# Rescheduling of edge one-hots, degree flag and count transposes, and a single-branch second layer on TensorE

A Trainium2 kernel in raw Bass, reviewed for correctness before it was run.

## The reference

~~~python
import numpy as np
import jax
import jax.numpy as jnp
def _softmax(x, axis=-1):
    return jax.nn.softmax(x, axis=axis)
def _gelu(x):
    return jax.nn.gelu(x, approximate=True)
def _silu(x):
    return jax.nn.silu(x)
def _sigmoid(x):
    return jax.nn.sigmoid(x)
def _layernorm(x, axis=-1, eps=1e-05):
    m = jnp.mean(x, axis=axis, keepdims=True)
    v = jnp.var(x, axis=axis, keepdims=True)
    return (x - m) / jnp.sqrt(v + eps)
def _scatter_add(tgt, idx, src, axis=0):
    return tgt.at[idx].add(src)
def _segment_sum(src, seg, n):
    return jax.ops.segment_sum(src, seg, n)
kernel_name = 'mk_gnn_preln_d2_gnn_r8_d3d61d'
def setup_inputs(seed: int=0):
    np.random.seed(seed)
    _w = jnp.asarray
    def _rec_inputs():
        import jax
        import jax.numpy as jnp
        _gk = jax.random.key(seed)
        x = 0.5 + 0.2886 * jax.random.normal(jax.random.fold_in(_gk, 1), (1250, 1024), jnp.float32)
        src = jax.random.randint(jax.random.fold_in(_gk, 2), (20000,), 0, 1250, jnp.int32)
        dst = jax.random.randint(jax.random.fold_in(_gk, 3), (20000,), 0, 1250, jnp.int32)
        _o = jnp.argsort(dst, stable=True)
        src = src[_o]
        dst = dst[_o]
        edge_weight = jax.random.uniform(jax.random.fold_in(_gk, 12), (20000,), jnp.float32, 0.0, 0.999998)
        return (x, src, dst, edge_weight)
    x, src, dst, edge_weight = _rec_inputs()
    def _L0_gnn_setup():
        import jax, jax.numpy as jnp
        import numpy as np
        N_NODES = 6250
        N_EDGES = 100000
        IN_SIZE = 1024
        EMB = 500
        key = jax.random.key(seed)
        ks = jax.random.split(key, 9)
        x = jax.random.uniform(ks[0], (N_NODES, IN_SIZE), dtype=jnp.float32)
        edge_index = jax.random.randint(ks[1], (2, N_EDGES), 0, N_NODES, dtype=jnp.int32)
        edge_weight = jax.random.uniform(ks[2], (N_EDGES,), dtype=jnp.float32)
        s = 0.05
        wenc = jax.random.normal(ks[3], (EMB, IN_SIZE), dtype=jnp.float32) * s
        benc = jax.random.normal(ks[4], (EMB,), dtype=jnp.float32) * s
        wdec = jax.random.normal(ks[5], (IN_SIZE, EMB), dtype=jnp.float32) * s
        bdec = jax.random.normal(ks[6], (IN_SIZE,), dtype=jnp.float32) * s
        conv_weight = jax.random.normal(ks[7], (EMB, EMB), dtype=jnp.float32) * 0.1
        lin_weight = jax.random.normal(ks[8], (EMB, EMB), dtype=jnp.float32) * 0.1 + jnp.eye(EMB, dtype=jnp.float32)
        return {'x': x, 'edge_index': edge_index, 'edge_weight': edge_weight, 'wenc': wenc, 'benc': benc, 'wdec': wdec, 'bdec': bdec, 'conv_weight': conv_weight, 'lin_weight': lin_weight}
    _L0_gnn_all = _L0_gnn_setup()
    _L0_gnn_in = {k: v for k, v in _L0_gnn_all.items() if k in ('wenc', 'benc', 'wdec', 'bdec', 'conv_weight', 'lin_weight')}
    del _L0_gnn_all
    def _L1_gnn_setup():
        import jax, jax.numpy as jnp
        import numpy as np
        N = 2500
        E = 40000
        D_IN = 1024
        D_OUT = 1024
        key = jax.random.key(seed)
        k1, k2, k3, k4 = jax.random.split(key, 4)
        x = jax.random.normal(k1, (N, D_IN), dtype=jnp.float32)
        edge_index = jax.random.randint(k2, (2, E), 0, N, dtype=jnp.int64)
        W = jax.random.normal(k3, (D_OUT, D_IN), dtype=jnp.float32) * (1.0 / np.sqrt(D_IN))
        b = jax.random.normal(k4, (D_OUT,), dtype=jnp.float32) * 0.01
        return {'x': x, 'edge_index': edge_index, 'W': W, 'b': b}
    _L1_gnn_all = _L1_gnn_setup()
    _L1_gnn_in = {k: v for k, v in _L1_gnn_all.items() if k in ('W', 'b')}
    del _L1_gnn_all
    return {'x': x, 'src': src, 'dst': dst, 'edge_weight': edge_weight, 'L0_gnn_wenc': _L0_gnn_in['wenc'], 'L0_gnn_benc': _L0_gnn_in['benc'], 'L0_gnn_wdec': _L0_gnn_in['wdec'], 'L0_gnn_bdec': _L0_gnn_in['bdec'], 'L0_gnn_conv_weight': _L0_gnn_in['conv_weight'], 'L0_gnn_lin_weight': _L0_gnn_in['lin_weight'], 'L1_gnn_W': _L1_gnn_in['W'], 'L1_gnn_b': _L1_gnn_in['b']}
def reference(x, src, dst, edge_weight, L0_gnn_wenc, L0_gnn_benc, L0_gnn_wdec, L0_gnn_bdec, L0_gnn_conv_weight, L0_gnn_lin_weight, L1_gnn_W, L1_gnn_b):
    import jax
    import jax.numpy as jnp
    def _L0_gnn_ref(x, edge_index, edge_weight, wenc, benc, wdec, bdec, conv_weight, lin_weight):
        import jax, jax.numpy as jnp
        import numpy as np
        N_NODES = 6250
        N_EDGES = 100000
        IN_SIZE = 1024
        EMB = 500
        h = jax.nn.sigmoid(x @ wenc.T + benc)
        h2 = h @ conv_weight
        src, dst = (edge_index[0], edge_index[1])
        msgs = h2[src] * edge_weight[:, None]
        agg = jax.ops.segment_sum(msgs, dst, num_segments=x.shape[0])
        hout = agg + h @ lin_weight.T
        p = hout @ wdec.T + bdec
        return p
    def _L1_gnn_ref(x, edge_index, W, b):
        import jax, jax.numpy as jnp
        import numpy as np
        N = 2500
        E = 40000
        D_IN = 1024
        D_OUT = 1024
        num_nodes = x.shape[0]
        self_idx = jnp.arange(num_nodes, dtype=edge_index.dtype)
        ei = jnp.concatenate([edge_index, jnp.stack([self_idx, self_idx], axis=0)], axis=1)
        row, col = (ei[0], ei[1])
        h = jnp.einsum('nd,od->no', x, W) + b
        deg = jnp.zeros((num_nodes,), dtype=h.dtype).at[row].add(1.0)
        deg_inv_sqrt = deg ** (-0.5)
        norm = deg_inv_sqrt[row] * deg_inv_sqrt[col]
        msg = norm[:, None] * h[col]
        out = jax.ops.segment_sum(msg, row, num_segments=num_nodes)
        return out
    edge_index = jnp.stack([src, dst])
    h = jnp.maximum(_layernorm(x, axis=-1), 0.0)
    x = x + _L0_gnn_ref(h, edge_index, edge_weight, L0_gnn_wenc, L0_gnn_benc, L0_gnn_wdec, L0_gnn_bdec, L0_gnn_conv_weight, L0_gnn_lin_weight)
    h = jnp.maximum(_layernorm(x, axis=-1), 0.0)
    x = x + _L1_gnn_ref(h, edge_index, L1_gnn_W, L1_gnn_b)
    return x
_drawn_inputs = setup_inputs
def setup_inputs(seed=0):
    import zlib
    import numpy as np
    out = dict(_drawn_inputs(seed))
    spreads = {}
    factors = {'L0_gnn_benc': 2.943, 'L0_gnn_bdec': 8.0, 'L1_gnn_b': 64.0}
    for name, (base, spread) in spreads.items():
        noise = np.random.default_rng([zlib.crc32(name.encode()), seed]).standard_normal(out[name].shape)
        drawn = base * np.exp(spread * noise) if base else spread * noise
        out[name] = jnp.asarray(drawn.astype(out[name].dtype))
    for name, factor in factors.items():
        out[name] = (out[name] * factor).astype(out[name].dtype)
    return out
~~~

## The kernel before

This version passed the check below.

Parts that the change does not touch are left out, as marked.

~~~python
from contextlib import ExitStack
import concourse.bass as bass
from concourse import mybir
ALU = mybir.AluOpType
ACT = mybir.ActivationFunctionType
AX = mybir.AxisListType.X
F32 = mybir.dt.float32
F32R = mybir.dt.float32r
F16 = mybir.dt.float16
BF16 = mybir.dt.bfloat16
I32 = mybir.dt.int32
U32 = mybir.dt.uint32
NODES, D, F, EDGES = 1250, 1024, 500, 20000
P = 125
T = NODES // P
KD = D // 128
KF = F // P
W = 25
NW = NODES // W
WC = W * T
WT = P // W
B = 2 * P
NB = NODES // B
BW = B // W
ALIGN = 32
SLOTS = 4
ROW = SLOTS * 128
CH = EDGES // P
RING = 8
UNITS = 13
STG = 4
XBANKS = 6
AFTER = 3
LATE = 3
ZRING = 9
HSCALE = 1024.0
MAGIC = 12582912.0
EPS = 1e-5
KEY, SLO, WHI, WLO = range(4)
def schedule():
    def norms(b):
        return [("stats", 2 * b), ("stats", 2 * b + 1), ("norm", 2 * b), ("norm", 2 * b + 1)]
    steps = norms(0) + [("edges",), ("hot", 0)]
    dense = [("t", 0, q) for q in range(KD // 2)] + norms(1)
    for b in range(1, NB):
        dense += [("t", b, q) for q in range(KD // 2)]
        if b == 1:
            dense += norms(2) + [("cut", "we", k) for k in range(KD)] + norms(3) + norms(4)
        dense += [("e", b - 1, f) for f in range(KF)]
    dense += [("e", NB - 1, f) for f in range(KF)]
    dense += [("load", "wl")]
    dense += [("cut", "wc", k) for k in range(KF)]
    dense += [("g", t) for t in range(T - AFTER)]
    cost = {"stats": 1.2, "norm": 0.4, "cut": 0.6, "t": 0.8, "e": 2.5, "g": 3.0, "load": 0.0}
    total, spent, w = sum(cost[s[0]] for s in dense), 0.0, 0
    for s in dense + [("end",)]:
        while w < NW and (w * total <= spent * NW or s[0] == "end"):
            steps += [("hot", w + 1)] * (w + 1 < NW) + [("win", w)]
            w += 1
        if s[0] != "end":
            steps += [s]
            spent += cost[s[0]]
    steps += [("general",)]
    steps += [("raw", 0)]
    for i in range(AFTER):
        steps += [("cut", "wl", k) for k in range(KF) if k % AFTER == i]
        steps += [("g", T - AFTER + i)]
    for n in range(NB):
        if n:
            steps += [("raw", n)]
        steps += [("unit", n, k) for k in range(T)] + [("s", n)]
        if n == 0:
            steps += [("degrees",)]
    steps += [("counts", 0)]
    steps += [("cut", "wd", k) for k in range(KF)]
    steps += [("c", 0, q) for q in range(3)]
    for t in range(T):
        steps += [("p", t), ("stats1", t)]
        counts = [("counts", t + 1)] + [("c", t + 1, q) for q in range(3)] if t + 1 < T - LATE else []
        steps += counts[:2] + [("norm1", t)] + counts[2:]
        steps += [("h1lo", t)]
    steps += [("load", "w1")]
    for t in range(T - LATE, T):
        steps += [("counts", t)] + [("c", t, q) for q in range(3)]
    steps += [("flag",), ("bias",)]
    for b in range(NB):
        for k in range(1 if b else 0, KD):
            if b == 0 and k >= KD // 2:
                steps += [("cut", "w1", k - KD // 2)]
            steps += [("z", b, k)]
        if b == 0:
            steps += [("cut", "w1", k) for k in range(KD // 2, KD)]
        if b + 1 < NB:
            steps += [("z", b + 1, 0)]
        steps += [("o", 2 * b + j) for j in range(2)]
    return steps
def build(nc, x, rows_src, rows_dst, rows_w, nat_src, nat_dst, nat_w,
          wenc, benc, wdec, bdec, wconv, wlin, w1, b1, out):
    adj = nc.dram_tensor("adj_scratch", (P, NW, 2 * WC), F32).ap()
    x1d = nc.dram_tensor("x1_scratch", (NODES, D), F32).ap()
# ... lines 101 to 103 left out
    STEPS = schedule()
    banks_of = {}
    accs, his, n_bank = {}, {}, 0
    for s in STEPS:
        if s[0] in "tegspczo" or s[0] in ("bias",):
            names = {"s": [(*s, f) for f in range(KF)] if s[0] == "s" else None,
                     "p": [(*s, i) for i in range(2)], "o": [(*s, i) for i in range(2)]}.get(s[0]) or [s]
            for g in names:
                accs[g] = len(accs)
                banks_of[g] = accs[g] % XBANKS
                if s[0] in "tegscz":
                    his[g] = len(his)
    cuts = {s: i for i, s in enumerate([s for s in STEPS if s[0] == "cut"])}
    with ExitStack() as ctx:
        base = (nc.sbuf_base + 31) // 32 * 32
        def at(name, shape, dt, off):
            assert base + off <= nc.sbuf_usable_end
            return nc.alloc_sbuf_tensor_at(name, shape, dt, offset=base + off)
        def sem(name):
            return ctx.enter_context(nc.semaphore(name))
# ... lines 124 to 147 left out
        dis_u = small("dis_u", [P, T], F32)
        dis16 = small("dis16", [P, T, 2], F16)
        csum = small("csum", [P, T], F32)
        cb = small("cb", [P, T], F32)
        degmax = small("degmax", [P, 1], F32)
        flag = small("flag", [1, 1], I32)
        epsc = small("epsc", [P, 1], F32)
        iota128 = small("iota128", [128, 128], F16)
# ... lines 156 to 163 left out
        CST = 20480
        assert top[0] <= CST, top[0]
        R1, R2, R3, R4, R5, R6, R7 = CST, 61440, 93440, 125440, 165440, 181440, 201920
        KEEP = 209920
        h0 = at("h0", [P, T, D], F32, R1)
        we = [at(f"we{i}", [128, KD, F], F32R, R2 + 16000 * i) for i in range(2)]
        h0T = [[at(f"h0T{b}{i}", [128, KD, B], F32R, R3 + 16000 * b + 8000 * i) for i in range(2)] for b in range(2)]
        hT = [at(f"hT{i}", [P, KF, NODES], F32R, R4 + 20000 * i) for i in range(2)]
        wc = [at(f"wc{i}", [P, KF, F], F32R, R5 + 8000 * i) for i in range(2)]
        sig = at("sig", [P, 2, B], F32, KEEP)
        ei = [at(f"ei{i}", [NW, ROW], I32, R4 + 2048 * i) for i in range(2)]
# ... lines 175 to 181 left out
        below = at("below", [NW // 10, 10, NW], F32, R4 + 2048 * 11 + 10016)
        hist = at("hist", [NW // 10, 10], F32, R4 + 2048 * 11 + 12032)
        o_key = at("o_key", [128, RING, WC], F32R, R6)
        o_src = [at(f"o_src{i}", [128, RING, 128], F32R, R6 + RING * WC * 4 + RING * 512 * i) for i in range(3)]
        stage = at("stage", [P, STG, 2 * WC], F32, R7)
        gen_i = [at(f"gen_i{i}", [P, CH], I32, R3 + 640 * i) for i in range(2)]
        gen = [at(f"gen{i}", [P, CH], F32, R3 + 640 * (2 + i)) for i in range(9)]
        g_ = [at(f"g{i}", [P, T, F], F32R, R1 + 20000 * i) for i in range(2)]
        wl = [at(f"wl{i}", [P, KF, F], F32R, R2 + 8000 * i) for i in range(2)]
        st = [at("st_hi", [P, KF, NODES], F32R, R2 + 16000), at("st_lo", [P, KF, NODES], F32R, R5)]
        oU = R2 + 16000 + 20000
        units = [at(f"unit{i}", [P, UNITS, B], F32R, oU + (UNITS * B * 4 + 31) // 32 * 32 * i) for i in range(2)]
        raw = at("raw", [P, 2, BW, W, T], F32, R5 + 20000)
        a2 = [at("a2_hi", [P, T, NODES], F16, R1), at("a2_lo", [P, T, NODES], F16, R5 - 25024)]
        x1 = at("x1", [P, 2, D], F32, R1 + 25024)
        craw = [at("craw0", [P, WT, W, T], F32, R1 + 25024 + 8192), at("craw1", [P, WT, W, T], F32, R5 + 20000 + 20480)]
        wd = [at("wd_hi", [P, KF, D], F32R, oU), at("wd_lo", [P, KF, D], F32R, R1 + 40320)]
        hr = at("hr", [P, D], F32, oU + 16384)
        h1 = [at("h1_hi", [P, T, D], F16, R5 - 25024 - 20480), at("h1_lo", [P, T, D], F16, R5 + 20000)]
        oW = R1 + 25024
        w1s = [at("w1_hi", [128, KD, D], F32R, oW), at("w1_lo", [128, KD, D], F32R, oW + 32768)]
        xo = at("xo", [P, 2, D], F32, oW + 65536)
        z = [at(f"z{i}", [128, ZRING, B], F32R, R5 + (4 * B * ZRING + 31) // 32 * 32 * i) for i in range(2)]
        bt = at("bt", [P, D], F32, R5 + 20000 + 20480)
        cut_of = {
            "we": (at("we_raw", [128, KD, F], F32, R2 + 16000), we),
            "wc": (at("wc_raw", [P, KF, F], F32, R5 + 8000), wc),
            "wl": (at("wl_raw", [P, KF, F], F32, R2 + 8000), wl),
            "wd": (at("wd_raw", [P, KF, D], F32, R1 + 40320), wd),
            "w1": (at("w1_raw", [128, KD, D], F32, oW + 32768), w1s),
        }
        assert oW + 65536 + 8192 <= R5 - 25024 - 20480 and R1 + 25024 + 8192 + 5024 <= R1 + 40320
        bank = [ctx.enter_context(nc.psum_tensor(f"bank{i}", [128, 512], F32)) for i in range(8)]
        wbank = bank[XBANKS:]
        GEN_STEPS = 7
# ... lines 217 to 219 left out
        x_in = [sem(f"x_in{t}") for t in range(T)]
        cut_in = {n: sem(f"{n}_in") for n in ("we", "wc", "wl", "wd", "w1_first", "w1_second")}
        raw_in = [sem(f"raw_in{i}") for i in range(2)]
        craw_in = [sem(f"craw_in{i}") for i in range(2)]
# ... lines 224 to 279 left out
        def acc_done(eng, g):
            eng.wait_ge(acc_ready, accs[g] + 1)
        def hi_done(eng, g):
            eng.wait_ge(hi_ready, his[g] + 1)
        def read_done(eng, g):
            eng.wait_ge(bank_free, accs[g] + 1)
        def cut_done(eng, name, k):
            eng.wait_ge(cut_ready, cuts["cut", name, k] + 1)
        def loaded(eng, name, k):
            if name == "w1":
# ... lines 290 to 302 left out
        def _(sp):
# ... lines 304 to 312 left out
            def load_raw(n):
                if n >= 2:
                    sp.wait_ge(unit_ready, T * (n - 1))
                sp.dma_start(raw[:, n % 2, :, :, :].rearrange("p w d s -> p w (d s)"),
                             adj[:, BW * n:BW * (n + 1), WC:2 * WC]).then_inc(raw_in[n % 2], 16)
            def load_x(t):
                if t >= 2:
                    sp.wait_ge(x1_out[t % 2], 16 * (t // 2))
                    sp.wait_ge(relu_ready, T + t - 1)
                sp.dma_start(x1[:, t % 2, :], x_t[:, t, :]).then_inc(xb_in[t % 2], 16)
            def load_counts(k):
                if k >= 2:
                    acc_done(sp, ("c", k - 2, 2))
                sp.dma_start(craw[k % 2][:].rearrange("p w d s -> p w (d s)"),
                             adj[:, WT * k:WT * (k + 1), 0:WC]).then_inc(craw_in[k % 2], 16)
            for s in STEPS:
                if s[0] == "win":
                    w = s[1]
                    sp.wait_ge(stage_ready, w + 1)
                    sp.dma_start(adj[:, w, :], stage[:, w % STG, :]).then_inc(stage_out[w % STG], 16)
                elif s[0] == "general":
# ... lines 334 to 336 left out
                    m = sp.value_load(missed[0:1, 0:1], min_val=0, max_val=1)
                    with sp.If(m != 0):
                        acc_done(sp, ("e", NB - 1, KF - 1))
                        for i, a in enumerate((nat_src, nat_dst)):
# ... lines 341 to 345 left out
                elif s == ("load", "wl"):
                    acc_done(sp, ("e", NB - 1, KF - 1))
                    sp.dma_start(cut_of["wl"][0][:], wlin.rearrange("(k p) f -> p k f", p=P)).then_inc(cut_in["wl"], 16)
                elif s == ("load", "w1"):
                    acc_done(sp, ("p", T - 1, 1))
                    for h, name in enumerate(("w1_first", "w1_second")):
                        ks = slice(KD // 2 * h, KD // 2 * (h + 1))
                        sp.dma_start(cut_of["w1"][0][:, ks, :],
                                     w1.rearrange("(k p) f -> p k f", p=128)[:, ks, :]).then_inc(cut_in[name], 16)
                elif s[0] == "raw":
                    if s[1] == 0:
                        load_raw(0)
                    if s[1] + 1 < NB:
                        load_raw(s[1] + 1)
                elif s[0] == "s" and s[1] == NB - 1:
                    sp.wait_ge(unit_used, (NB - 1) * (T - 1) + 1)
                    sp.dma_start(cut_of["wd"][0][:], wdec.rearrange("(k p) f -> p k f", p=P)).then_inc(cut_in["wd"], 16)
                    acc_done(sp, ("s", NB - 1, KF - 1))
                    load_counts(0)
                    load_counts(1)
                    load_x(0)
                    load_x(1)
                elif s[0] == "norm1":
                    t = s[1]
                    read_done(sp, ("p", t, 1))
                    sp.dma_start(x1_t[:, t, :], x1[:, t % 2, :]).then_inc(x1_out[t % 2], 16)
                    if t + 2 < T:
                        load_x(t + 2)
                elif s[0] == "c" and s[2] == 2 and s[1] + 2 < T:
                    load_counts(s[1] + 2)
                elif s[0] == "o":
                    t = s[1]
                    if t == 0:
                        for i in range(2):
                            sp.wait_ge(x1_out[i], 16 * (T // 2))
                        sp.wait_ge(h1_ready, T)
                    if t >= 2:
                        sp.wait_ge(out_done[t % 2], 16 * (t // 2))
                    sp.dma_start(xo[:, t % 2, :], x1_t[:, t, :]).then_inc(xo_in[t % 2], 16)
                    if t >= 1:
                        read_done(sp, ("o", t - 1, 1))
                        sp.dma_start(out_t[:, t - 1, :], xo[:, (t - 1) % 2, :]).then_inc(out_done[(t - 1) % 2], 16)
            read_done(sp, ("o", T - 1, 1))
            sp.dma_start(out_t[:, T - 1, :], xo[:, (T - 1) % 2, :]).then_inc(out_done[(T - 1) % 2], 16)
            for i in range(2):
                sp.wait_ge(out_done[i], 16 * (T // 2))
        @block.gpsimd
        def _(pool):
            def iota(o, pattern, first, step):
                nc.gpsimd.iota(o, pattern, base=first, channel_multiplier=step,
                               allow_small_or_imprecise_dtypes=True).then_inc(iotas, 1)
            iota(lane[:], [[1, 128]], 0, 0)
            iota(pcol[:], [[0, 1]], 0, 1)
# ... lines 399 to 408 left out
            pool.wait_ge(iotas, 9)
            for s in STEPS:
                if s[0] == "win":
                    w = s[1]
                    pool.wait_ge(stage_ready, w + 1)
# ... lines 414 to 445 left out
        def _(act):
            for s in STEPS:
# ... lines 448 to 452 left out
                elif s[0] in ("stats", "stats1"):
                    t = s[1]
                    act.wait_ge(iotas, 9)
                    act.wait_ge(mv_ready, T * (s[0] == "stats1") + t + 1)
                    nc.scalar.activation(std[:, t:t + 1], mv[:, t, 1:2], ACT.Sqrt, bias=epsc[:]).then_inc(std_ready, 1)
                elif s[0] == "degrees":
                    act.wait_ge(deg_sums, 1)
                    nc.scalar.activation(dsq[:], deg[:], ACT.Sqrt).then_inc(dsq_ready, 1)
                elif s[0] == "cut":
                    raw_w, parts = cut_of[s[1]]
                    loaded(act, s[1], s[2])
                    if s[1:] == ("w1", 0):
                        acc_done(act, ("c", T - 1, 2))
                        for i in range(2):
                            act.wait_ge(x1_out[i], 16 * (T // 2))
                        act.wait_ge(h1_ready, T)
                    if s[1:] == ("wd", 0):
                        acc_done(act, ("s", NB - 1, KF - 1))
                    nc.scalar.copy(parts[0][:, s[2], :], raw_w[:, s[2], :]).then_inc(cut_hi, 1)
                elif s[0] == "t":
                    b, q = s[1:]
# ... lines 474 to 478 left out
                elif s[0] == "e":
# ... lines 480 to 489 left out
                    nc.scalar.activation(hT[0][:, f, B * b:B * (b + 1)], ps, ACT.Sigmoid,
                                         bias=benc_c[:, f:f + 1]).then_inc(hi_ready, 1)
                elif s[0] == "g":
                    t = s[1]
# ... lines 494 to 544 left out
                elif s[0] == "norm1":
                    t = s[1]
                    act.wait_ge(rstd_ready, T + t + 1)
                    if t >= 1:
                        act.wait_ge(h1_ready, t)
                    nc.scalar.activation(hr[:], x1[:, t % 2, :], ACT.Relu, bias=nbias[:, t:t + 1],
                                         scale=rstd[:, t:t + 1])
                    nc.scalar.activation(h1[0][:, t, :], x1[:, t % 2, :], ACT.Relu, bias=nbias[:, t:t + 1],
                                         scale=rstd[:, t:t + 1]).then_inc(relu_ready, 1)
                elif s[0] == "c":
                    k, q = s[1:]
                    c0, c1 = 4 * P * q, min(4 * P * (q + 1), NODES)
                    acc_done(act, s)
                    nc.scalar.copy(a2[0][:, k, c0:c1], bank[banks_of[s]][0:P, 0:c1 - c0]).then_inc(hi_ready, 1)
                elif s[0] == "z":
                    b, k = s[1:]
                    acc_done(act, s)
                    z_free(act, b, k)
                    nc.scalar.copy(z[0][:, (b * KD + k) % ZRING, :], bank[banks_of[s]][:, 0:B]).then_inc(hi_ready, 1)
                elif s[0] == "o":
                    t = s[1]
# ... lines 566 to 570 left out
        def _(dve):
# ... lines 572 to 611 left out
            for s in STEPS:
# ... lines 613 to 675 left out
                elif s[0] == "general":
                    dve.wait_ge(missed_ready, 1)
                    m = dve.value_load(missed[0:1, 0:1], min_val=0, max_val=1)
                    with dve.If(m != 0):
# ... lines 680 to 694 left out
                        v.tensor_tensor(wlo.bitcast(F32R), wt, whi, ALU.subtract).then_inc(gen_used, 1)
                        with dve.Fori(0, NW) as w:
                            with dve.Fori(0, CH) as c:
                                dve.wait_ge(gen_used, w * CH + c + 1)
                                at_c = lambda t: t[:, bass.ds(c, 1)]
# ... lines 700 to 718 left out
                        hi_done(dve, g)
                        v.tensor_tensor(st[1][:, f, B * n:B * (n + 1)], bank[banks_of[g]][0:P, 0:B],
                                        st[0][:, f, B * n:B * (n + 1)].bitcast(F32), ALU.subtract).then_inc(bank_free, 1)
                elif s[0] == "degrees":
                    dve.wait_ge(deg_ready, 1)
                    link(v.tensor_reduce(deg[:], dacc[:].rearrange("p (d s) -> p s d", s=T), AX, ALU.add))
                    v.tensor_scalar(deg[:], deg[:], 1.0, None, ALU.add).then_inc(deg_sums, 1)
                    dve.wait_ge(dsq_ready, 1)
                    link(v.reciprocal(dis[:], dsq[:]))
                    v.tensor_scalar(dis_u[:], dis[:], 1.0 / HSCALE, None, ALU.mult)
                    link(v.tensor_scalar(dis_s[:], dis[:], HSCALE, None, ALU.mult))
                    link(v.tensor_copy(dis16[:, :, 0], dis_s[:]))
                    v.tensor_tensor(dis16[:, :, 1], dis_s[:], dis16[:, :, 0], ALU.subtract).then_inc(dis_ready, 1)
                    link(v.tensor_reduce(degmax[:], deg[:], AX, ALU.max))
                    v.tensor_scalar(degmax[:], degmax[:], 2048.0, None, ALU.is_gt).then_inc(deg_large, 1)
                    dve.wait_ge(flag_acc, 1)
                    v.tensor_scalar(flag[:], bank[6][0:1, 0:1], 0.0, None, ALU.is_gt).then_inc(flag_ready, 1)
                    dve.wait_ge(dis_ready, 1)
                elif s[0] == "p":
                    t = s[1]
                    dve.wait_ge(xb_ready, t + 1)
                    for i in range(2):
                        g = ("p", t, i)
                        acc_done(dve, g)
                        ins = v.tensor_tensor(x1[:, t % 2, 512 * i:512 * (i + 1)], bank[banks_of[g]][0:P, :],
                                              x1[:, t % 2, 512 * i:512 * (i + 1)], ALU.add).then_inc(bank_free, 1)
                elif s[0] == "stats1":
                    read_done(dve, ("p", s[1], 1))
                    statistics(s[1], x1[:, s[1] % 2, :])
                elif s[0] == "norm1":
                    norm(s[1], 1)
                elif s[0] == "h1lo":
                    t = s[1]
                    dve.wait_ge(relu_ready, T + t + 1)
                    v.tensor_tensor(h1[1][:, t, :], hr[:], h1[0][:, t, :], ALU.subtract).then_inc(h1_ready, 1)
                elif s[0] == "c":
                    k, q = s[1:]
                    c0, c1 = 4 * P * q, min(4 * P * (q + 1), NODES)
                    hi_done(dve, s)
                    v.tensor_tensor(a2[1][:, k, c0:c1], bank[banks_of[s]][0:P, 0:c1 - c0], a2[0][:, k, c0:c1],
                                    ALU.subtract).then_inc(bank_free, 1)
                elif s[0] == "bias":
                    acc_done(dve, s)
                    pc = bank[banks_of[s]][0:P, 0:2 * T].rearrange("p (t i) -> p t i", i=2)
                    v.tensor_reduce(csum[:], pc, AX, ALU.add).then_inc(bank_free, 1)
                    read_done(dve, s)
                    v.tensor_tensor(cb[:], csum[:], dis_u[:], ALU.mult).then_inc(cb_ready, 1)
                elif s[0] == "z":
                    b, k = s[1:]
                    hi_done(dve, s)
                    slot = (b * KD + k) % ZRING
                    v.tensor_tensor(z[1][:, slot, :], bank[banks_of[s]][:, 0:B], z[0][:, slot, :].bitcast(F32),
                                    ALU.subtract).then_inc(bank_free, 1)
                elif s[0] == "o":
# ... lines 773 to 775 left out
                        g = ("o", t, i)
                        acc_done(dve, g)
                        xs = xo[:, t % 2, 512 * i:512 * (i + 1)]
                        v.scalar_tensor_tensor(xs, bank[banks_of[g]][0:P, :], dis_u[:, t:t + 1], xs, ALU.mult,
                                               ALU.add).then_inc(bank_free, 1)
        @block.tensor
        def _(pe):
            def take(g):
                if accs[g] >= XBANKS:
                    pe.wait_ge(bank_free, accs[g] - XBANKS + 1)
                return bank[banks_of[g]]
            def product(o, lhs, rhs, first, last):
                pe.matmul(o, lhs[0], rhs[0], start=first, stop=False, skip_group_check=True)
                pe.matmul(o, lhs[0], rhs[1], start=False, stop=False, skip_group_check=True)
                return pe.matmul(o, lhs[1], rhs[0], start=False, stop=last, skip_group_check=True)
            pe.wait_ge(onehots_nat, 1)
            for c in range(CH):
                ins = pe.matmul(bank[0][0:NW // 10, 0:10], nat_a[:, c, :], nat_b[:, c, :], start=(c == 0), stop=(c == CH - 1))
            ins.then_inc(hist_ready, 1)
            pe.wait_ge(hist_copied, 1)
            for c in range(10):
                ins = pe.matmul(bank[1][0:NW, 0:1], below[:, c, :], hist[:, c:c + 1], start=(c == 0), stop=(c == 9))
            ins.then_inc(starts_acc, 1)
            for s in STEPS:
                if s[0] == "edges":
                    pe.wait_ge(fields_ready, 1)
                    for i in range(4):
                        for j in range(SLOTS):
                            c = ((i % 2) * SLOTS + j) * NW
                            ins = pe.transpose(bank[2 + i // 2][:, c:c + NW], fld[:, i, 128 * j:128 * (j + 1)], ident[0:NW, 0:NW])
                    ins.then_inc(fields_turned, 1)
                    pe.wait_ge(fields_ready, 2)
                    pe.matmul(bank[4][0:1, 0:1], cap[:], ones[0:NW, 0:1], start=True, stop=True).then_inc(cap_acc, 1)
                    pe.wait_ge(missed_ready, 1)
                elif s[0] == "win":
                    w = s[1]
                    if w >= 2:
                        pe.wait_ge(stage_ready, w - 1)
                    o = wbank[w % 2]
                    for j in range(SLOTS):
# ... lines 816 to 819 left out
                        key = o_key[:, r, :]
                        pe.matmul(o[:, 0:WC], o_src[0][:, r, :], key, start=(j == 0), stop=(j == SLOTS - 1), skip_group_check=True)
                        pe.matmul(o[:, WC:2 * WC], o_src[1][:, r, :], key, start=False, stop=False, skip_group_check=True)
                        ins = pe.matmul(o[:, WC:2 * WC], o_src[2][:, r, :], key, start=False, stop=(j == SLOTS - 1),
                                        skip_group_check=True)
                        ins.then_inc(pair_used, 1)
                elif s[0] == "t":
                    b, q = s[1:]
                    o = take(s)
                    pe.wait_ge(relu_ready, 2 * b + 2)
                    for i in range(2):
                        for j in range(2):
                            k, t = 2 * q + i, 2 * b + j
                            ins = pe.transpose(o[:, B * i + P * j:B * i + P * (j + 1)], h0[:, t, 128 * k:128 * (k + 1)],
                                               ident[0:P, 0:P])
                    ins.then_inc(acc_ready, 1)
                elif s[0] == "e":
                    b, f = s[1:]
                    o = take(s)[0:P, 0:B]
                    read_done(pe, ("t", b, KD // 2 - 1))
                    for k in range(KD):
                        cut_done(pe, "we", k)
                        ins = product(o, [we[i][:, k, P * f:P * (f + 1)] for i in range(2)],
                                      [h0T[b % 2][i][:, k, :] for i in range(2)], k == 0, k == KD - 1)
                    ins.then_inc(acc_ready, 1)
                elif s[0] == "g":
                    t = s[1]
                    o = take(s)[0:P, 0:F]
                    read_done(pe, ("e", t // 2, KF - 1))
                    for k in range(KF):
                        cut_done(pe, "wc", k)
                        ins = product(o, [hT[i][:, k, P * t:P * (t + 1)] for i in range(2)],
                                      [wc[i][:, k, :] for i in range(2)], k == 0, k == KF - 1)
                    ins.then_inc(acc_ready, 1)
                elif s[0] == "general":
                    pe.wait_ge(missed_ready, 1)
                    m = pe.value_load(missed[0:1, 0:1], min_val=0, max_val=1)
                    with pe.If(m != 0):
                        def pair(k, first):
                            pe.wait_ge(gen_pair, k + 1)
                            key, o = o_key[0:P, 0, :], wbank[0]
                            pe.matmul(o[:, 0:WC], o_src[0][0:P, 0, :], key, start=first, stop=False, skip_group_check=True)
                            pe.matmul(o[:, WC:2 * WC], o_src[1][0:P, 0, :], key, start=False, stop=False, skip_group_check=True)
                            pe.matmul(o[:, WC:2 * WC], o_src[2][0:P, 0, :], key, start=False, stop=False,
                                      skip_group_check=True).then_inc(gen_used, 1)
                        pe.wait_ge(stage_ready, NW)
                        with pe.Fori(0, NW) as w:
                            pe.wait_ge(gen_deg, w + 1)
                            pair(w * CH, True)
                            with pe.Fori(1, CH) as c:
                                pair(w * CH + c, False)
                elif s[0] == "s":
                    n = s[1]
                    o = []
                    for f in range(KF):
                        o.append(take(("s", n, f))[0:P, 0:B])
                        for k in range(KF):
                            cut_done(pe, "wl", k)
                            product(o[f], [wl[i][:, k, P * f:P * (f + 1)] for i in range(2)],
                                    [hT[i][:, k, B * n:B * (n + 1)] for i in range(2)], k == 0, False)
                    read_done(pe, ("g", T - 1))
                    for k in range(T):
                        u = n * T + k
                        pe.wait_ge(unit_ready, u + 1)
                        for f in range(KF):
                            ins = product(o[f], [g_[i][:, k, P * f:P * (f + 1)] for i in range(2)],
                                          [units[i][:, u % UNITS, :] for i in range(2)], False, k == T - 1)
                            if k == T - 1:
                                ins.then_inc(acc_ready, 1)
                        if k < T - 1:
                            ins.then_inc(unit_used, 1)
                elif s[0] == "p":
                    t = s[1]
                    for i in range(2):
                        g = ("p", t, i)
                        o = take(g)[0:P, :]
                        read_done(pe, ("s", t // 2, KF - 1))
                        for k in range(KF):
                            cut_done(pe, "wd", k)
                            ins = product(o, [st[j][:, k, P * t:P * (t + 1)] for j in range(2)],
                                          [wd[j][:, k, 512 * i:512 * (i + 1)] for j in range(2)], k == 0, k == KF - 1)
                        ins.then_inc(acc_ready, 1)
                elif s[0] == "c":
                    k, q = s[1:]
                    o = take(s)
                    pe.wait_ge(diag_ready, k + 1)
                    tiles = range(4 * q, min(4 * q + 4, T))
                    for j, t in enumerate(tiles):
                        ins = pe.transpose(o[0:P, P * j:P * (j + 1)],
                                           craw[k % 2][:, :, :, t].rearrange("p w d -> p (w d)"), ident[0:P, 0:P])
                    ins.then_inc(acc_ready, 1)
                elif s[0] == "degrees":
                    pe.wait_ge(deg_large, 1)
                    pe.matmul(bank[6][0:1, 0:1], degmax[:], ones[0:P, 0:1], start=True, stop=True).then_inc(flag_acc, 1)
                elif s[0] == "flag":
                    pe.wait_ge(flag_ready, 1)
                    large = pe.value_load(flag[0:1, 0:1], min_val=0, max_val=1)
                elif s[0] == "bias":
                    o = take(s)
                    pe.wait_ge(dis_ready, 1)
                    read_done(pe, ("c", T - 2, 2))
                    for t in range(T):
                        def add(part, k, first, last):
                            return pe.matmul(o[0:P, 2 * t:2 * t + 2], a2[part][:, k, P * t:P * (t + 1)], dis16[:, k, :],
                                             start=first, stop=last, skip_group_check=True)
                        for k in range(T - 1):
                            add(0, k, k == 0, False)
                        with pe.If(large != 0):
                            for k in range(T):
                                add(1, k, False, False)
                        read_done(pe, ("c", T - 1, 2))
                        ins = add(0, T - 1, False, True)
                    ins.then_inc(acc_ready, 1)
                elif s[0] == "z":
                    b, f = s[1:]
                    o = take(s)[:, 0:B]
                    pe.wait_ge(h1_ready, T)
                    def add(part, k, first, last):
                        for i in range(2):
                            ins = pe.matmul(o, h1[i][:, k, 128 * f:128 * (f + 1)], a2[part][:, k, B * b:B * (b + 1)],
                                            start=first and i == 0, stop=last and i == 1, skip_group_check=True)
                        return ins
                    for k in range(T - 1):
                        add(0, k, k == 0, False)
                    with pe.If(large != 0):
                        for k in range(T):
                            add(1, k, False, False)
                    add(0, T - 1, False, True).then_inc(acc_ready, 1)
                elif s[0] == "o":
                    t = s[1]
                    for i in range(2):
                        g = ("o", t, i)
                        o = take(g)[0:P, :]
                        read_done(pe, ("z", t // 2, KD - 1))
                        c = P * (t % 2)
                        for k in range(KD):
                            cut_done(pe, "w1", k)
                            slot = (t // 2 * KD + k) % ZRING
                            ins = product(o, [z[j][:, slot, c:c + P] for j in range(2)],
                                          [w1s[j][:, k, 512 * i:512 * (i + 1)] for j in range(2)], k == 0, k == KD - 1)
                        ins.then_inc(acc_ready, 1)
def kernel(**inputs):
    import numpy as np
    import concourse.bacc as bacc
    from concourse.bass_utils import run_bass_kernel_spmd
    a = {k: np.ascontiguousarray(v) for k, v in inputs.items()}
    def rows(v, pad):
        v = np.concatenate([v, np.full(ROW + ALIGN, pad, v.dtype)])
        return np.ascontiguousarray(np.lib.stride_tricks.sliding_window_view(v, ROW)[0:EDGES + ALIGN:ALIGN])
    def natural(v):
        return np.ascontiguousarray(v.reshape(P, CH))
    arrays = {
        "x": a["x"],
        "rows_src": rows(a["src"], 0), "rows_dst": rows(a["dst"], -1), "rows_w": rows(a["edge_weight"], 0),
        "nat_src": natural(a["src"]), "nat_dst": natural(a["dst"]), "nat_w": natural(a["edge_weight"]),
        "wenc": np.ascontiguousarray(a["L0_gnn_wenc"].T), "benc": np.ascontiguousarray(a["L0_gnn_benc"].reshape(KF, P).T),
        "wdec": np.ascontiguousarray(a["L0_gnn_wdec"].T), "bdec": a["L0_gnn_bdec"].reshape(1, D),
        "wconv": a["L0_gnn_conv_weight"], "wlin": np.ascontiguousarray(a["L0_gnn_lin_weight"].T),
        "w1": np.ascontiguousarray(a["L1_gnn_W"].T), "b1": a["L1_gnn_b"].reshape(1, D),
    }
    nc = bacc.Bacc("TRN2", target_bir_lowering=False, num_devices=1)
    args = [nc.dram_tensor(n, v.shape, mybir.dt.from_np(v.dtype), kind="ExternalInput").ap() for n, v in arrays.items()]
    out = nc.dram_tensor("out", (NODES, D), F32, kind="ExternalOutput").ap()
    build(nc, *args, out)
    r = run_bass_kernel_spmd(nc, [arrays], core_ids=[0])
    return r.results[0]["out"]
~~~

## The change

The change removes stalls from a hand-scheduled two-layer GNN kernel. One-hot windows are prepared one step earlier relative to the dense work. The large-degree test leaves the critical `degrees` step, and the first count block is loaded while the last aggregation is still running, into a buffer that is already free. More count transposes are interleaved with the decoder. All of TensorE's layer-1 work after the flag moves into `layer1(parts)`, so the flag is branched on once per variant instead of inside the bias and z accumulation groups.

~~~diff
--- before.py
+++ after.py
@@ -30,18 +30,18 @@
 UNITS = 13
 STG = 4
 XBANKS = 6
 AFTER = 3
-LATE = 3
+LATE = 1
 ZRING = 9
 HSCALE = 1024.0
 MAGIC = 12582912.0
 EPS = 1e-5
 KEY, SLO, WHI, WLO = range(4)
 def schedule():
     def norms(b):
         return [("stats", 2 * b), ("stats", 2 * b + 1), ("norm", 2 * b), ("norm", 2 * b + 1)]
-    steps = norms(0) + [("edges",), ("hot", 0)]
+    steps = norms(0) + [("edges",), ("hot", 0), ("hot", 1)]
     dense = [("t", 0, q) for q in range(KD // 2)] + norms(1)
     for b in range(1, NB):
         dense += [("t", b, q) for q in range(KD // 2)]
         if b == 1:
@@ -54,9 +54,9 @@
     cost = {"stats": 1.2, "norm": 0.4, "cut": 0.6, "t": 0.8, "e": 2.5, "g": 3.0, "load": 0.0}
     total, spent, w = sum(cost[s[0]] for s in dense), 0.0, 0
     for s in dense + [("end",)]:
         while w < NW and (w * total <= spent * NW or s[0] == "end"):
-            steps += [("hot", w + 1)] * (w + 1 < NW) + [("win", w)]
+            steps += [("win", w)] + [("hot", w + 2)] * (w + 2 < NW)
             w += 1
         if s[0] != "end":
             steps += [s]
             spent += cost[s[0]]
@@ -68,13 +68,14 @@
     for n in range(NB):
         if n:
             steps += [("raw", n)]
         steps += [("unit", n, k) for k in range(T)] + [("s", n)]
-        if n == 0:
-            steps += [("degrees",)]
+        if n < 2:
+            steps += [("degrees",), ("large",)][n:n + 1]
     steps += [("counts", 0)]
-    steps += [("cut", "wd", k) for k in range(KF)]
+    steps += [("cut", "wd", k) for k in range(KF // 2)]
     steps += [("c", 0, q) for q in range(3)]
+    steps += [("cut", "wd", k) for k in range(KF // 2, KF)]
     for t in range(T):
         steps += [("p", t), ("stats1", t)]
         counts = [("counts", t + 1)] + [("c", t + 1, q) for q in range(3)] if t + 1 < T - LATE else []
         steps += counts[:2] + [("norm1", t)] + counts[2:]
@@ -193,9 +194,9 @@
         units = [at(f"unit{i}", [P, UNITS, B], F32R, oU + (UNITS * B * 4 + 31) // 32 * 32 * i) for i in range(2)]
         raw = at("raw", [P, 2, BW, W, T], F32, R5 + 20000)
         a2 = [at("a2_hi", [P, T, NODES], F16, R1), at("a2_lo", [P, T, NODES], F16, R5 - 25024)]
         x1 = at("x1", [P, 2, D], F32, R1 + 25024)
-        craw = [at("craw0", [P, WT, W, T], F32, R1 + 25024 + 8192), at("craw1", [P, WT, W, T], F32, R5 + 20000 + 20480)]
+        craw = [at("craw0", [P, WT, W, T], F32, R5 + 20000 + 20480), at("craw1", [P, WT, W, T], F32, R1 + 25024 + 8192)]
         wd = [at("wd_hi", [P, KF, D], F32R, oU), at("wd_lo", [P, KF, D], F32R, R1 + 40320)]
         hr = at("hr", [P, D], F32, oU + 16384)
         h1 = [at("h1_hi", [P, T, D], F16, R5 - 25024 - 20480), at("h1_lo", [P, T, D], F16, R5 + 20000)]
         oW = R1 + 25024
@@ -359,12 +360,12 @@
                         load_raw(s[1] + 1)
                 elif s[0] == "s" and s[1] == NB - 1:
                     sp.wait_ge(unit_used, (NB - 1) * (T - 1) + 1)
                     sp.dma_start(cut_of["wd"][0][:], wdec.rearrange("(k p) f -> p k f", p=P)).then_inc(cut_in["wd"], 16)
+                    load_counts(0)
                     acc_done(sp, ("s", NB - 1, KF - 1))
-                    load_counts(0)
+                    load_x(0)
                     load_counts(1)
-                    load_x(0)
                     load_x(1)
                 elif s[0] == "norm1":
                     t = s[1]
                     read_done(sp, ("p", t, 1))
@@ -730,11 +731,12 @@
                     link(v.tensor_copy(dis16[:, :, 0], dis_s[:]))
                     v.tensor_tensor(dis16[:, :, 1], dis_s[:], dis16[:, :, 0], ALU.subtract).then_inc(dis_ready, 1)
                     link(v.tensor_reduce(degmax[:], deg[:], AX, ALU.max))
                     v.tensor_scalar(degmax[:], degmax[:], 2048.0, None, ALU.is_gt).then_inc(deg_large, 1)
+                    dve.wait_ge(dis_ready, 1)
+                elif s[0] == "large":
                     dve.wait_ge(flag_acc, 1)
                     v.tensor_scalar(flag[:], bank[6][0:1, 0:1], 0.0, None, ALU.is_gt).then_inc(flag_ready, 1)
-                    dve.wait_ge(dis_ready, 1)
                 elif s[0] == "p":
                     t = s[1]
                     dve.wait_ge(xb_ready, t + 1)
                     for i in range(2):
@@ -787,8 +789,46 @@
             def product(o, lhs, rhs, first, last):
                 pe.matmul(o, lhs[0], rhs[0], start=first, stop=False, skip_group_check=True)
                 pe.matmul(o, lhs[0], rhs[1], start=False, stop=False, skip_group_check=True)
                 return pe.matmul(o, lhs[1], rhs[0], start=False, stop=last, skip_group_check=True)
+            def layer1(parts):
+                for s in STEPS[STEPS.index(("flag",)) + 1:]:
+                    if s[0] == "bias":
+                        o = take(s)
+                        pe.wait_ge(dis_ready, 1)
+                        for k in range(T):
+                            read_done(pe, ("c", k, 2))
+                            for t in range(T):
+                                for part in parts:
+                                    ins = pe.matmul(o[0:P, 2 * t:2 * t + 2], a2[part][:, k, P * t:P * (t + 1)],
+                                                    dis16[:, k, :], start=(k == 0 and t == 0 and part == 0),
+                                                    stop=(k == T - 1 and part == parts[-1]), skip_group_check=True)
+                        ins.then_inc(acc_ready, 1)
+                    elif s[0] == "z":
+                        b, f = s[1:]
+                        o = take(s)[:, 0:B]
+                        pe.wait_ge(h1_ready, T)
+                        for k in range(T):
+                            for part in parts:
+                                for i in range(2):
+                                    ins = pe.matmul(o, h1[i][:, k, 128 * f:128 * (f + 1)], a2[part][:, k, B * b:B * (b + 1)],
+                                                    start=(k == 0 and part == 0 and i == 0),
+                                                    stop=(k == T - 1 and part == parts[-1] and i == 1),
+                                                    skip_group_check=True)
+                        ins.then_inc(acc_ready, 1)
+                    elif s[0] == "o":
+                        t = s[1]
+                        for i in range(2):
+                            g = ("o", t, i)
+                            o = take(g)[0:P, :]
+                            read_done(pe, ("z", t // 2, KD - 1))
+                            c = P * (t % 2)
+                            for k in range(KD):
+                                cut_done(pe, "w1", k)
+                                slot = (t // 2 * KD + k) % ZRING
+                                ins = product(o, [z[j][:, slot, c:c + P] for j in range(2)],
+                                              [w1s[j][:, k, 512 * i:512 * (i + 1)] for j in range(2)], k == 0, k == KD - 1)
+                            ins.then_inc(acc_ready, 1)
             pe.wait_ge(onehots_nat, 1)
             for c in range(CH):
                 ins = pe.matmul(bank[0][0:NW // 10, 0:10], nat_a[:, c, :], nat_b[:, c, :], start=(c == 0), stop=(c == CH - 1))
             ins.then_inc(hist_ready, 1)
@@ -907,58 +947,19 @@
                     for j, t in enumerate(tiles):
                         ins = pe.transpose(o[0:P, P * j:P * (j + 1)],
                                            craw[k % 2][:, :, :, t].rearrange("p w d -> p (w d)"), ident[0:P, 0:P])
                     ins.then_inc(acc_ready, 1)
-                elif s[0] == "degrees":
+                elif s[0] == "large":
                     pe.wait_ge(deg_large, 1)
                     pe.matmul(bank[6][0:1, 0:1], degmax[:], ones[0:P, 0:1], start=True, stop=True).then_inc(flag_acc, 1)
                 elif s[0] == "flag":
                     pe.wait_ge(flag_ready, 1)
                     large = pe.value_load(flag[0:1, 0:1], min_val=0, max_val=1)
-                elif s[0] == "bias":
-                    o = take(s)
-                    pe.wait_ge(dis_ready, 1)
-                    read_done(pe, ("c", T - 2, 2))
-                    for t in range(T):
-                        def add(part, k, first, last):
-                            return pe.matmul(o[0:P, 2 * t:2 * t + 2], a2[part][:, k, P * t:P * (t + 1)], dis16[:, k, :],
-                                             start=first, stop=last, skip_group_check=True)
-                        for k in range(T - 1):
-                            add(0, k, k == 0, False)
-                        with pe.If(large != 0):
-                            for k in range(T):
-                                add(1, k, False, False)
-                        read_done(pe, ("c", T - 1, 2))
-                        ins = add(0, T - 1, False, True)
-                    ins.then_inc(acc_ready, 1)
-                elif s[0] == "z":
-                    b, f = s[1:]
-                    o = take(s)[:, 0:B]
-                    pe.wait_ge(h1_ready, T)
-                    def add(part, k, first, last):
-                        for i in range(2):
-                            ins = pe.matmul(o, h1[i][:, k, 128 * f:128 * (f + 1)], a2[part][:, k, B * b:B * (b + 1)],
-                                            start=first and i == 0, stop=last and i == 1, skip_group_check=True)
-                        return ins
-                    for k in range(T - 1):
-                        add(0, k, k == 0, False)
+                    with pe.If(large == 0):
+                        layer1((0,))
                     with pe.If(large != 0):
-                        for k in range(T):
-                            add(1, k, False, False)
-                    add(0, T - 1, False, True).then_inc(acc_ready, 1)
-                elif s[0] == "o":
-                    t = s[1]
-                    for i in range(2):
-                        g = ("o", t, i)
-                        o = take(g)[0:P, :]
-                        read_done(pe, ("z", t // 2, KD - 1))
-                        c = P * (t % 2)
-                        for k in range(KD):
-                            cut_done(pe, "w1", k)
-                            slot = (t // 2 * KD + k) % ZRING
-                            ins = product(o, [z[j][:, slot, c:c + P] for j in range(2)],
-                                          [w1s[j][:, k, 512 * i:512 * (i + 1)] for j in range(2)], k == 0, k == KD - 1)
-                        ins.then_inc(acc_ready, 1)
+                        layer1((0, 1))
+                    break
 def kernel(**inputs):
     import numpy as np
     import concourse.bacc as bacc
     from concourse.bass_utils import run_bass_kernel_spmd
~~~

## The check

The check is the build for the chip, then a run in the instruction-level simulator with its race detector on. The run must end, and the outputs must be finite and agree with the reference within bounds. The ways it can end:

A. it passes
B. a data race: two accesses to the same memory (SBUF, PSUM or DRAM) that nothing orders, a PSUM bank conflict among them
C. a semaphore race: a wait that different increments can meet, or an increment or clear that is not ordered with a wait and can change what the wait sees
D. deadlock or hang: instructions wait on each other for ever, whether the build finds the cycle, the simulator stops, or the run times out
E. NaN or inf turns up in an output or on the way
F. wrong values: finite, but they differ from the reference by more than the check allows
G. a read of memory that was never written or still holds another tile's data, or an access out of bounds
H. the build refuses the kernel: no space, an operand or instruction that the hardware rules do not allow, or a check of the builder such as low-precision accumulation
I. the chip stops the program with an error

## The review, before the run

**One-hot ring.** The old order was hot 0, hot 1, win 0, hot 2, win 1. The new order of hot and win steps is identical; only the dense steps around them move. `RING` 8 over `SLOTS` 4 holds two windows. Hot w+2 reuses the slots of hot w, and win w comes before it. Hot steps still run 0 to 24 once each. Every dependency between different steps points to the earlier one in an order shared by all engines, so no cycle between steps appears.

**Swapped `craw` buffers: the place deserving least trust.** `load_counts(0)` now runs before `acc_done(sp, ("s", NB - 1, KF - 1))`.
- `craw0` spans 205920 to 210920. `raw` ends at 205440 and `h1_lo` at 205920, so neither overlaps.
- It does overlap `stage` (201920 to 209920) and `sig` (209920 to 211920).
- SP first waits for `unit_used` ≥ 4·9+1 = 37, which PE reaches inside s 4. PE has by then passed `large`, which waits `deg_large`. DVE raises that after `deg_ready`, so window accumulation is over.
- The last `sig` read belongs to the e steps. PE has passed their `read_done` in g.
- Stage-out DMAs must already be complete for `load_raw` to read `adj`. That wait lies in lines not shown.
- `craw1` moves to 53696–58696, inside `g_[1]`. Its load stays after `acc_done` of s 4. `x1` ends at 53696 and `wd_lo` starts at 60800.

**Later users of those bytes.** `w1_hi` covers `craw1`. ACT's `("w1", 0)` cut waits for `("c", T - 1, 2)`, the last `craw1` reader. `bt` now shares with `craw0`, whose last reader is c 8. Any guard that protected the old c 9 reader is stronger than needed.

**Load counts.** With `LATE = 1`, c 1 to 8 fall in the loop and c 9 after it. `load_counts(k)` is issued at c(k−2, 2), always before counts k. Load 9 is issued at c(7, 2). SP's `load_x(t + 2)` waits for relu t, which needs c(t+1, 0), whose load is already issued. No cycle.

**PSUM banks.** `accs`, `his` and `cuts` are rebuilt from `STEPS`. `take` waits for the evacuation six groups earlier, whatever the order. `layer1` visits bias, z and o in `STEPS` order, so `acc_ready` stays aligned. `take` changes no build-time state, so building both branches is harmless.

**Bias accumulation.** k is now the outer loop with one start at `k == 0 and t == 0 and part == 0`. Ten column pairs share one bank. By the Trainium skill's PSUM page, a first matmul clears the written bits of the whole 2 KiB bank over its quadrants. Every output uses partitions 0 to 124, so later pairs overwrite and then accumulate. The window code already relies on this, with `start=False` on `o[:, WC:2 * WC]`. Per-element addition order is unchanged when the flag is 0.

**Operand readiness in `layer1`.** Bias waits `read_done(pe, ("c", k, 2))` before using block k. After k = 9 all of `a2` is ready for z, which also waits `h1_ready` T. The o steps keep their `z` and `cut_done` waits.

**Flag.** DVE `degrees` no longer waits for `flag_acc`; it still waits `dis_ready`. PE `large` waits `deg_large` before writing bank 6, which no `accs` group uses and whose windows are over by then. DVE reads it after `flag_acc`, and PE loads the flag after `flag_ready`. The step follows s 1 on both engines.

**Branches.** `large == 0` and `large != 0` are exclusive, and exactly one performs the increments. Waits and increments inside `If` already occur in the general path. `break` skips only steps that `layer1` has handled. The `==` form is new here, a small build risk.

**wd cuts.** Splitting them keeps `("wd", 0)` and its wait first, and the later cuts follow in ACT order. PE waits `cut_done` for each k.

A 86%, B 5%, C 1%, D 2%, E 0.5%, F 2%, G 1%, H 2%, I 0.5%

Forecast: A

## The result

The version passed the check.

## Which parts matter

Each of these was run through the same check:

- the change without its part at lines 34 to 34 (from `LATE = 3`) of the kernel before: passed the check
- the change without its part at lines 911 to 960 (from `elif s[0] == "degrees":`) of the kernel before: passed the check

## Why

The version passed. Both runs with a part left out also passed: one put `LATE = 3` back, the other put the old TensorE steps back. So neither `LATE = 1` nor `layer1` is needed for correctness, and neither breaks it. The other explanations below are traced from the code, and the slips named are not run.

**Early load of count block 0.** SP first waits `sp.wait_ge(unit_used, (NB - 1) * (T - 1) + 1)`, which is 4·9+1 = 37. That proves only that k = 0 of `("s", 4)` is done.
- `craw0` is now at R5+40480, bytes 205920 to 210920. Nothing in the s steps reads there: `raw` ends at 205440 and `st_lo` at 185440.
- Without the swap, the early DMA would land at 53696 to 58696. `g_[1]` occupies 40480 to 60480 at 2000 bytes per tile, so tiles 6 to 9 would be overwritten while `("s", 4)` still had to read them.
- `craw1` now has that address, and `load_counts(1)` stays after `acc_done(sp, ("s", NB - 1, KF - 1))`. `load_x(0)` stays behind the same wait, since `x1` also lies over `g_[1]`.

**Reuse of the `craw1` bytes by `w1_hi`.** Block 9 is odd, so the last reader of that place is now c 9 instead of c 8. ACT already waits `acc_done(act, ("c", T - 1, 2))` before `("w1", 0)`. A guard written for c 8 alone would no longer cover that reader by itself.

**Bias in one bank.** With k outermost, ten column pairs accumulate at once. Only `start=(k == 0 and t == 0 and part == 0)` clears the written bits. The Trainium skill's PSUM page says a starting matmul clears the whole 2 KiB bank over its quadrants. A start for every t at k = 0 would clear the earlier pairs' bits, and their k = 0 terms would be overwritten at k = 1. With the flag at 0, each output adds its terms in the old order.

**Flag.** DVE's `large` step waits `flag_acc`, and PE's `large` waits `deg_large`. DVE raises `deg_large` in the earlier `degrees` step, so neither waits on a later step of the other. Had DVE kept the `flag_acc` wait in `degrees`, after s 0, while PE raised it after s 1, any work of DVE that PE needs for s 1 would have stood behind that wait. If DVE helps to make the units of s 1, which is in lines left out, that is a deadlock.

**Branches.** `large == 0` and `large != 0` are exclusive. Each body walks the same `STEPS` suffix and raises `acc_ready` once per group, so `accs` stays aligned. `break` loses nothing, because TensorE only has bias, z and o steps after the flag.

**One-hots and `LATE`.** The hot/win sequence is the same h0 h1 w0 h2 w1 as before; only its place among dense steps moves. For k ≥ 2, load k is issued at c(k−2, 2), before counts k, for both values of `LATE`.

**Not settled.** 20000 random edges over 1250 nodes give about 16 per node, so a degree above 2048 is not to be expected. `layer1((0, 1))` was therefore built but, by that estimate, not executed. The `stage_out` waits before `load_raw` are in lines left out. No run isolates the buffer swap, and no timing is shown.

## On a chip

The single bias start rests on zero-region behaviour that the PSUM page reports as measured on trn2: 125 output partitions touch all four quadrants, so one start covers them. The code leaves the branch for large degrees unproved for values on the expected inputs, and nothing shown speaks about speed or float32r accuracy on a chip.

## The review in hindsight

The forecast was right. The deciding step was to place `craw0` and `craw1` in bytes and ask what `unit_used` ≥ 37 proves. Of the earlier buffers shown, the new `craw0` touches only `stage` and `sig`, both finished with, while the place inside `g_[1]` keeps its `acc_done` wait. The bias check was also sound: one start for ten pairs, tied to the bank-wide clearing of written bits.

Four small gaps remain. The review counted hot steps 0 to 24, but `NW` is 1250 // 25 = 50, so they run 0 to 49; its argument does not change. The review did not say that the swap is what makes the early load legal; the old address would have put the DMA on `g_[1]` tiles 6 to 9. It argued that window accumulation was over from `deg_ready`, whose increment is in lines not shown. It also did not say that the expected degrees keep the flag at 0, so that `layer1((0, 1))` would be built but not executed.

It named the `stage_out` wait as not visible, which was fair. Its worry about the `==` form of the branch is closed by the run.

## What to carry to other kernels

When a DMA is moved ahead of a wait, compute the byte range of its destination and list what still reads or writes it at the weaker wait; a buffer swap may be the part that makes the move legal. After swapping two alternating buffers, find the last reader of each address again, since odd and even blocks end at different steps. When a loop order change leaves several accumulation groups open in the same PSUM bank and 32-partition quadrants, only the first matmul issued there may carry the start flag; check too that the groups use disjoint columns. When the signalling side of a handshake moves to a later step, check whether the wait on the other engine now stands in front of work that the signaller needs first.
